# A change to a kernel

A Trainium2 kernel in raw Bass. Each change is traced through the code before it is run; then its result is given, and at the end why.

## The inputs

The reference program's inputs, by name, type and shape:

~~~text
L0_attn_x: float32 [2, 1024, 128]
L0_attn_W_qkv: float32 [384, 128]
L0_attn_b_qkv: float32 [384]
L0_ffn_gate_w: float32 [8, 128]
L0_ffn_experts_gate_up: float32 [8, 352, 128]
L0_ffn_experts_down: float32 [8, 128, 176]
L0_ffn_shared_gate_w: float32 [352, 128]
L0_ffn_shared_up_w: float32 [352, 128]
L0_ffn_shared_down_w: float32 [128, 352]
L0_ffn_shared_expert_gate_w: float32 [1, 128]
L1_attn_wq: float32 [128, 128]
L1_attn_wk: float32 [128, 128]
L1_attn_wv: float32 [128, 128]
L1_attn_wo: float32 [128, 128]
L1_ffn_ln_g: float32 [128]
L1_ffn_ln_b: float32 [128]
L1_ffn_wq: float32 [128, 128]
L1_ffn_wk: float32 [128, 128]
L1_ffn_wv: float32 [128, 128]
L1_ffn_wo: float32 [128, 128]
L1_ffn_gate_w: float32 [8, 128]
L1_ffn_w1: float32 [8, 128, 512]
L1_ffn_b1: float32 [8, 512]
L1_ffn_w2: float32 [8, 512, 128]
L1_ffn_b2: float32 [8, 128]
L2_attn_Wq: float32 [128, 128]
L2_attn_Wk: float32 [128, 128]
L2_attn_Wv: float32 [128, 128]
L2_attn_Wo: float32 [128, 128]
L2_ffn_W_fc: float32 [512, 128]
L2_ffn_ln_w: float32 [512]
L2_ffn_ln_b: float32 [512]
L2_ffn_W_proj: float32 [128, 512]
L3_attn_q_w: float32 [128, 128]
L3_attn_q_b: float32 [128]
L3_attn_k_w: float32 [128, 128]
L3_attn_k_b: float32 [128]
L3_attn_v_w: float32 [128, 128]
L3_attn_v_b: float32 [128]
L3_attn_o_w: float32 [128, 128]
L3_attn_o_b: float32 [128]
L3_attn_ln1_w: float32 [128]
L3_attn_ln1_b: float32 [128]
L3_attn_ln2_w: float32 [128]
L3_attn_ln2_b: float32 [128]
L3_attn_dec_w: float32 [128, 16]
L3_attn_dec_b: float32 [16]
L3_attn_f1_w: float32 [128, 512]
L3_attn_f1_b: float32 [512]
L3_attn_f2_w: float32 [512, 128]
L3_attn_f2_b: float32 [128]
L3_ffn_w1: float32 [512, 128]
L3_ffn_b1: float32 [512]
L3_ffn_w2: float32 [128, 512]
L3_ffn_b2: float32 [128]
~~~

## The kernel

This version passes the check below. Parts that the changes do not touch are left out, as marked.

~~~python
import struct
from collections import namedtuple
from contextlib import ExitStack
import concourse.bass as bass
from concourse import mybir
F32 = mybir.dt.float32
BF16 = mybir.dt.bfloat16
ACT = mybir.ActivationFunctionType
ALU = mybir.AluOpType
AXX = mybir.AxisListType.X
P = 128
D = 128
BATCH, SEQ = 2, 1024
TOKENS = BATCH * SEQ
TILES = TOKENS // P
CHUNK = 512
CHUNKS = TOKENS // CHUNK
TPC = CHUNK // P
# ... lines 19 to 23 left out
PAIRS = WAYS // 2
TAIL = INTER - P
FF = 512
FT = FF // P
TP = 0
# ... lines 29 to 35 left out
    def settle(self, eng, ins):
        self.done(ins)
        eng.wait_ge(self.sem, self.base + self.n)
# ... lines 39 to 41 left out
def macaron(nc, a, out):
    with ExitStack() as ctx:
# ... lines 44 to 47 left out
        def sems(tag, names):
            return Sems(nc, tag, names)
        ps = ctx.enter_context(nc.psum_tensor("ps", [P, 8, 512], F32))[:, :, :]
        x = sb("x", [P, TILES * D])
        xnT = sb("xnT", [P, TOKENS])
        res = sb("res", [P, TILES * D])
        xn = sb("xn", [P, 2, TPC, D])
# ... lines 55 to 58 left out
        shift = sb("shift", [P, CHUNKS, TPC])
        rstd = sb("rstd", [P, CHUNKS, TPC])
        rstd1 = sb("rstd1", [P, CHUNKS, TPC])
# ... lines 62 to 66 left out
        ones = sb("ones", [P, P])
# ... lines 68 to 94 left out
        class Carve:
            def __init__(self):
                self.at = 0
            def __call__(self, n, dt=F32):
                words = n if dt == F32 else n // 2
                view = arena[:, self.at:self.at + words]
                self.at += words
                assert self.at <= ARENA, self.at
                return view if dt == F32 else view.bitcast(dt)
# ... lines 104 to 112 left out
        def col(name, k=0):
            return cols[:, col_at[name] + k:col_at[name] + k + 1]
# ... lines 115 to 118 left out
        def norm_stats(dve, s, t, src, g):
            b = g % CHUNKS
            for n in range(TPC):
                last = nc.vector.bn_stats(stat[:, b, n, :], src(n))
            t.settle(dve, last)
            for n in range(TPC):
                last = nc.vector.bn_aggr(mv[:, b, n, :], stat[:, b, n, :])
            last.then_inc(s.stats, 1)
        def norm_apply(dve, s, src, dst, g):
            b = g % CHUNKS
            dve.wait_ge(s.rstd, g + 1)
            for n in range(TPC):
                last = nc.vector.tensor_scalar(dst(n), src(n), mv[:, b, n, 0:1],
                                               rstd[:, b, n:n + 1], ALU.subtract, ALU.mult)
            return last
        def norm_chunk(dve, s, t, rows_of, ch, g0=0, k0=0):
# ... lines 135 to 153 left out
        def x_rows(ch):
            return lambda n: x[:, ch * CHUNK + n * D:ch * CHUNK + (n + 1) * D]
        def res_rows(ch):
            return lambda n: res[:, ch * CHUNK + n * D:ch * CHUNK + (n + 1) * D]
# ... lines 158 to 160 left out
        def ahead_apply(dve, s, g, after, turned=CHUNKS):
# ... lines 162 to 165 left out
        def norm_gpsimd(pool, s, t, g, double=False):
            if g == 0:
                pool.sem_inc(s.rstd, 1)
                return
            rstd_gpsimd(pool, s, t, g, double)
# ... lines 171 to 184 left out
        def norm_tensor(pe, s, k, bank=TP):
            pe.wait_ge(s.xn, k + 1)
            if k:
                pe.wait_ge(s.xT, k)
            for n in range(TPC):
                last = nc.tensor.transpose(ps[:, bank, n * P:(n + 1) * P], xn[:, k % 2, n, :],
                                           ident[:, :])
            last.then_inc(s.tp, 1)
# ... lines 193 to 195 left out
        RING, FIRST_UP, Y_BANK, GATE = 5, 1, 6, 7
        LAG, HID_RING = 10, 13
        GROUPS = ((0, 1), (1, CHUNKS))
        def moe(tag, after):
# ... lines 200 to 202 left out
            sg = c(3 * CHUNK).rearrange("p (n t) -> p n t", n=3)
# ... lines 204 to 207 left out
            ex = c(TILES * 9).rearrange("p (n e) -> p n e", e=9)
# ... lines 209 to 214 left out
            wd = dram(f"{tag}_w", [CHUNKS, 9, CHUNK])
# ... lines 216 to 237 left out
            def tensor(pe):
                def up(n):
# ... lines 240 to 251 left out
                def down(n):
                    ch, i = divmod(n, ALL_HID)
                    if n == 0:
                        pe.wait_ge(s.shift, 2)
                    if i == 0 and ch:
                        pe.wait_ge(s.ycopy, ch)
                    pe.wait_ge(s.hw, n + 1)
                    nc.tensor.matmul(ps[:, Y_BANK, :], moe_dn[:, i * D:(i + 1) * D],
                                     hid[:, n % HID_RING, :], start=i == 0, stop=i == ALL_HID - 1)\
                        .then_inc(s.dn, 1)
# ... lines 262 to 276 left out
                def turn_logits(g):
                    first, end = GROUPS[g]
                    pe.wait_ge(s.gcopy, end)
                    bank = GATE if g == 0 else Y_BANK
# ... lines 281 to 319 left out
            def scalar(act):
                def copy_turned(ch):
                    act.wait_ge(s.tp, ch + 1)
                    nc.scalar.activation(xnT[:, ch * CHUNK:(ch + 1) * CHUNK], ps[:, TP, :], ACT.Copy)\
                        .then_inc(s.xT, 1)
# ... lines 325 to 375 left out
            def vector(dve):
                t = Tally(s.vec)
                def gating(g):
# ... lines 379 to 381 left out
                    bank = GATE if g == 0 else Y_BANK
# ... lines 383 to 398 left out
                    low = lower.rearrange("p (e f) -> p e f", e=8).unsqueeze(1).to_broadcast([P, m, 8, 8])
# ... lines 400 to 430 left out
                def add(ch):
# ... lines 432 to 460 left out
        def attention(tag, after, hd, full, rope, scale, double):
# ... lines 462 to 695 left out
            def tensor(pe):
                def project(ch, side):
# ... lines 698 to 700 left out
                    banks = proj_banks(ch, side)
# ... lines 702 to 765 left out
                def out_project(ch, n):
# ... lines 767 to 863 left out
                if double:
                    pe.wait_ge(s.x, CHUNKS)
                    xf = xnT.rearrange("p (m t) -> p m t", m=2)
                    def up(e):
                        for f in range(FT):
                            if e:
                                pe.wait_ge(s.gel, 4 * (e - 1) + f + 1)
                            nc.tensor.matmul(ps[:, 2 + f, 0:2 * P], w1[:, e * FF + f * P:e * FF + (f + 1) * P],
                                             xf[:, :, e * P:(e + 1) * P], start=True, stop=True)\
                                .then_inc(s.up, 1)
                    def dn(e):
# ... lines 875 to 892 left out
            def scalar(act):
                act.sem_inc(s.ex, 3)
                act.sem_inc(s.ocp, 1)
                def copy_turned(ch):
                    act.wait_ge(s.tp, ch + 1)
                    t = slice(ch * CHUNK, (ch + 1) * CHUNK)
                    if double:
                        nc.scalar.activation(xnT[:, t], ps[:, TURNED, :], ACT.Identity,
                                             bias=col("ln_b"), scale=col("ln_g")).then_inc(s.xT, 1)
                    else:
                        nc.scalar.activation(xnT[:, t], ps[:, TURNED, :], ACT.Copy).then_inc(s.xT, 1)
# ... lines 904 to 984 left out
                if double:
                    for e in range(EXPERTS):
                        for f in range(FT):
# ... lines 988 to 990 left out
                            nc.scalar.activation(hT2[:, e % 2, f, :], ps[:, 2 + f, 0:2 * P], ACT.Gelu,
                                                 bias=col("b1_l1", FT * e + f)).then_inc(s.gel, 1)
# ... lines 993 to 1064 left out
            def vector(dve):
# ... lines 1066 to 1078 left out
                def rotate(ch, side):
                    tt = slice((ch % 2) * CHUNK, (ch % 2 + 1) * CHUNK)
                    m = ch % 2
                    b0, b1 = proj_banks(ch, side)
# ... lines 1083 to 1168 left out
            return dict(early=table, sync=sync, tensor=tensor, scalar=scalar, gpsimd=gpsimd, vector=vector,
                        sems=s)
        hid2 = sb("hid2", [P, 2 * FT * 2 * P])
        def retention(tag, after):
# ... lines 1173 to 1186 left out
            HEADS = 4 * GROUP
# ... lines 1188 to 1196 left out
            def sync(sp):
                for dst, name in ((tab, "r0_tab"), (blocks, "same"), (one_of, "one_of"),
                                  (place, "place")):
                    sp.dma_start(dst, a[name]).then_inc(s.tab, 16)
# ... lines 1201 to 1292 left out
            def scalar(act):
                def copy_turned(ch):
                    act.wait_ge(s.tp, ch + 1)
                    nc.scalar.activation(xnT[:, ch * CHUNK:(ch + 1) * CHUNK], ps[:, TP, :], ACT.Copy)\
                        .then_inc(s.xT, 1)
# ... lines 1298 to 1309 left out
                def single_heads(w):
# ... lines 1311 to 1314 left out
                    for j in range(GROUP):
                        h = GROUP * g + j
                        last = nc.scalar.activation(qz[:, w % 3, j, :],
                                                    qT[:, ch * CHUNK:(ch + 1) * CHUNK], ACT.Identity,
                                                    bias=one_of[:, HEADS:HEADS + 1],
# ... lines 1320 to 1337 left out
            def vector(dve):
                t = Tally(s.vec)
                norm_chunk(dve, s, t, x_rows, 0)
                for ch in range(CHUNKS):
                    if ch + 1 < CHUNKS:
                        norm_chunk(dve, s, t, x_rows, ch + 1)
                    tt = slice((ch % 2) * CHUNK, (ch % 2 + 1) * CHUNK)
# ... lines 1345 to 1377 left out
                def add(ch):
# ... lines 1379 to 1399 left out
        def ternary_mlp(tag, after):
# ... lines 1401 to 1403 left out
            hT = c(2 * FF).rearrange("p (n f) -> p n f", n=2)
# ... lines 1405 to 1409 left out
            def tensor(pe):
                def up(n):
                    if n >= 2:
                        pe.wait_ge(s.gel, n - 1)
                    nc.tensor.matmul(ps[:, 1 + n % 2, :], xnT[:, n * P:(n + 1) * P], w2fc[:, :],
                                     start=True, stop=True).then_inc(s.up, 1)
                def turn(n):
                    pe.wait_ge(s.hn, n + 1)
                    if n >= 2:
                        pe.wait_ge(s.hT, n - 1)
# ... lines 1420 to 1423 left out
                def down(n):
                    pe.wait_ge(s.hT, n + 1)
                    if n >= 2 * TPC:
                        pe.wait_ge(s.x, n // TPC - 1)
                    for f in range(FT):
                        last = nc.tensor.matmul(ps[:, 5 + n // TPC % 2, n % TPC * P:(n % TPC + 1) * P],
                                                hT[:, n % 2, f * P:(f + 1) * P], w2pj[:, f, :],
                                                start=f == 0, stop=f == FT - 1)
                    last.then_inc(s.y, 1)
                norm_tensor(pe, s, 0)
                norm_tensor(pe, s, 1)
                for n in range(TILES + 3):
                    if n % TPC == 0 and n // TPC + 2 < CHUNKS:
                        norm_tensor(pe, s, n // TPC + 2)
                    if n < TILES:
                        pe.wait_ge(s.xT, n // TPC + 1)
# ... lines 1440 to 1444 left out
            def scalar(act):
                def copy_turned(ch):
                    act.wait_ge(s.tp, ch + 1)
                    nc.scalar.activation(xnT[:, ch * CHUNK:(ch + 1) * CHUNK], ps[:, TP, :], ACT.Copy)\
                        .then_inc(s.xT, 1)
                copy_turned(0)
                copy_turned(1)
                for n in range(TILES + 2):
                    if n % TPC == 0 and n // TPC + 2 < CHUNKS:
                        copy_turned(n // TPC + 2)
                    if n < TILES:
                        act.wait_ge(s.up, n + 1)
                        if n >= 2:
                            act.wait_ge(s.hn, n - 1)
                        nc.scalar.activation(hh[:, n % 2, :], ps[:, 1 + n % 2, :], ACT.Gelu)\
                            .then_inc(s.gel, 1)
                    if n >= 2:
# ... lines 1462 to 1470 left out
                        last.then_inc(s.hT, 1)
# ... lines 1472 to 1484 left out
            def vector(dve):
# ... lines 1486 to 1488 left out
                for n in range(TILES + 1):
                    if n % TPC == 0 and n // TPC + 2 < CHUNKS:
                        norm_chunk(dve, s, t, x_rows, n // TPC + 2)
                    if n < TILES:
                        k = n % 2
                        dve.wait_ge(s.gel, n + 1)
# ... lines 1495 to 1509 left out
            def add(dve, ch):
                dve.wait_ge(s.y, TPC * (ch + 1))
                r = slice(ch * CHUNK, (ch + 1) * CHUNK)
                nc.vector.scalar_tensor_tensor(x[:, r], ps[:, 5 + ch % 2, :], 0.5, x[:, r],
                                               ALU.mult, ALU.add).then_inc(s.x, 1)
            return dict(tensor=tensor, scalar=scalar, gpsimd=gpsimd, vector=vector, sems=s)
        def mlp_tensor(pe, s, w_in, w_out, b_row, hT):
            def up(ch):
                for f in range(FT):
                    if ch:
                        pe.wait_ge(s.gel, 4 * (ch - 1) + f + 1)
                    nc.tensor.matmul(ps[:, 1 + f, :], w_in[:, f * P:(f + 1) * P],
                                     xnT[:, ch * CHUNK:(ch + 1) * CHUNK], start=True, stop=True)\
                        .then_inc(s.up, 1)
            def down(ch):
                pe.wait_ge(s.gel, 4 * ch + 4)
                if ch >= 2:
                    pe.wait_ge(s.x, ch - 1)
                for n in range(TPC):
                    at = ps[:, 5 + ch % 2, n * P:(n + 1) * P]
                    for f in range(FT):
                        nc.tensor.matmul(at, hT[:, ch % 2, f, n * P:(n + 1) * P], w_out[:, f, :],
                                         start=f == 0, stop=False)
                    last = nc.tensor.matmul(at, ones[0:1, :], row(b_row), start=False, stop=True)
                last.then_inc(s.y, 1)
            norm_tensor(pe, s, 0)
            for ch in range(CHUNKS + 1):
                if ch + 1 < CHUNKS:
                    norm_tensor(pe, s, ch + 1)
                if ch < CHUNKS:
                    pe.wait_ge(s.xT, ch + 1)
                    up(ch)
                if ch:
                    down(ch - 1)
        def mlp_gelu(act, s, hT, bias_name, ch):
            for f in range(FT):
                act.wait_ge(s.up, 4 * ch + f + 1)
                if ch >= 2:
# ... lines 1548 to 1554 stand in the diff
            def tensor(pe):
                mlp_tensor(pe, s, w3a, w3b, ROW_L3B2, hT)
            def scalar(act):
                for ch in range(CHUNKS + 1):
                    if ch < CHUNKS:
                        act.wait_ge(s.tp, ch + 1)
                        nc.scalar.activation(xnT[:, ch * CHUNK:(ch + 1) * CHUNK], ps[:, TP, :],
                                             ACT.Copy).then_inc(s.xT, 1)
                    if ch:
                        mlp_gelu(act, s, hT, "l3w_b1", ch - 1)
# ... lines 1565 to 1570 left out
            def vector(dve):
                t = Tally(s.vec)
                norm_chunk(dve, s, t, x_rows, 0)
                norm_chunk(dve, s, t, x_rows, 1)
                for ch in range(CHUNKS):
                    if ch + 2 < CHUNKS:
                        norm_chunk(dve, s, t, x_rows, ch + 2)
                    dve.wait_ge(s.y, ch + 1)
                    r = slice(ch * CHUNK, (ch + 1) * CHUNK)
                    nc.vector.scalar_tensor_tensor(x[:, r], ps[:, 5 + ch % 2, :], 0.5,
                                                   x[:, r], ALU.mult, ALU.add).then_inc(s.x, 1)
                    if ch == 2:
# ... lines 1583 to 1641 stand in the diff
                        pe.wait_ge(s.oT, 1)
                    for h in range(2):
                        nc.tensor.matmul(ps[:, (4 if e < 8 else 6) + h, :], w,
                                         fw[:, n % 3, h * CHUNK:(h + 1) * CHUNK],
                                         start=e in (0, 8), stop=False, skip_group_check=True)
                    pe.wait_ge(s.bq, n + 1)
                    for h in range(2):
                        last = nc.tensor.matmul(ps[:, (4 if e < 8 else 6) + h, :], w,
# ... lines 1650 to 1720 stand in the diff
                        last = nc.scalar.activation(res_rows(ch)(n), x_rows(ch)(n), ACT.Identity,
# ... lines 1722 to 1738 stand in the diff
                    outer_gpsimd(pool, s, t, ch)
                    pool.wait_ge(s.rstd1, ch + 1)
                    t.settle(pool, nc.gpsimd.tensor_tensor(shift[:, ch, :], mv[:, ch, :, 0], rstd1[:, ch, :],
# ... lines 1742 to 1781 stand in the diff
                    if item:
                        v = 8 * b + item - 1
                        src = ps[:, 2 * (v % 2):2 * (v % 2) + 2, :].rearrange("p b t -> p (b t)")
                        dve.wait_ge(s.vps, v + 1)
                        nc.vector.scalar_tensor_tensor(src, src, col("l3_vb", item - 1), phk[:, bb],
                                                       ALU.add, ALU.mult).then_inc(s.kv, 1)
                        dve.wait_ge(s.kv, v + 1)
                    else:
                        src = phk[:, bb]
                    if n >= 3:
                        dve.wait_ge(s.acc, n - 2)
                    nc.vector.tensor_tensor_scan(fw[:, n % 3, :], lam[:, bb], src, 0.0,
                                                 ALU.mult, ALU.add).then_inc(s.fw, 1)
                    nc.vector.tensor_tensor_scan(
                        bw[:, n % 3, 0:SEQ - 1][:, ::-1], src[:, 1:SEQ][:, ::-1],
                        lam[:, b * SEQ + 1:(b + 1) * SEQ][:, ::-1], 0.0, ALU.add, ALU.mult)\
                        .then_inc(s.bw, 1)
                def denominators(b):
                    bb = slice(b * SEQ, (b + 1) * SEQ)
                    dve.wait_ge(s.acc, 9 * b + 1)
                    nc.vector.tensor_scalar(oT[:, bb], ps[:, 6:8, :].rearrange("p b t -> p (b t)"),
# ... lines 1803 to 1846 stand in the diff
        gam = cw(8)
        def boot_sync(sp):
            for dst, name in ((x, "x"), (ident, "ident"), (masks, "masks"), (lower, "lower"),
                              (cols[:, 0:n_cols - 4], "cols"), (rows[0:1, :], "rows"), (raw_fc, "fc2"),
                              (raw_pj, "pj2"), (raw_a, "w13"), (raw_b, "w23")):
                sp.dma_start(dst, a[name]).then_inc(boot.const, 16)
            for dst, name in ((moe_gate, "gate0"), (moe_up, "up0"), (moe_dn, "down0")):
                sp.dma_start(dst, a[name]).then_inc(moe_sem, 16)
        NBOOT = 160
        def boot_gpsimd(pool):
            pool.wait_ge(boot.bw, 1)
# ... lines 1858 to 1875 left out
        def boot_vector(dve):
            t = Tally(boot.vec)
            dve.wait_ge(boot.const, NBOOT)
            nc.vector.memset(neghalf[:, :], -0.5).then_inc(boot.bw, 1)
# ... lines 1880 to 1915 left out
            ahead_apply(dve, boot, 0, "single", 0)
        ROOT8 = 1.0 / 8.0 ** 0.5
        layers = [
            (moe, ("m0",)),
            (retention, ("a0",)),
            (moe, ("m1",)),
            (attention, ("f1", 4, True, None, 0.5, True)),
            (attention, ("a1", 8, False, "r1", ROOT8, False)),
            (attention, ("f2", 4, True, None, 0.5, True)),
# ... lines 1925 to 1931 stand in the diff
        last_sems = sems("final", "out")
        def finish_sync(sp):
            sp.dma_start(out.rearrange("(n p) d -> p n d", p=P),
                         x.rearrange("p (n d) -> p n d", d=D)).then_inc(last_sems.out, 16)
            sp.wait_ge(last_sems.out, 16)
        def run(part, ahead=None):
            loaded = [nc.alloc_semaphore(name=f"{ahead}_loaded")] if ahead in WEIGHTS else []
            def sync(sp):
                if "early" in part:
                    part["early"](sp)
                if loaded:
                    total = load_projections(sp, loaded[0], ahead)
                if "sync" in part:
                    part["sync"](sp)
                if loaded:
                    sp.wait_ge(loaded[0], total)
# ... lines 1948 to 1958 left out
            nc.clear_and_free_semaphores(list(part["sems"]) + loaded)
            nc.all_engine_barrier()
        run(dict(sync=boot_sync, tensor=boot_tensor, scalar=boot_scalar, vector=boot_vector,
                 gpsimd=boot_gpsimd, sems=boot))
        for n, (make, args) in enumerate(layers):
            after = None
            if n + 1 < len(layers):
                double = layers[n + 1][0] is lion or layers[n + 1][1][-1] is True
                after = "outer" if double else "single"
            run(make(args[0], after, *args[1:]), layers[n + 1][1][0] if after else None)
        run(dict(sync=finish_sync, sems=last_sems))
def _layout(i):
# ... lines 1971 to 1984 left out
    dn = np.asarray(i["L0_ffn_experts_down"])
    sg, su, sd = (np.asarray(i["L0_ffn_shared_" + n + "_w"]) for n in ("gate", "up", "down"))
# ... lines 1987 to 1989 left out
    up = np.zeros((UPS_, P, D), f)
    down = np.zeros((P, PAIRS * 3, D), f)
# ... lines 1992 to 2036 left out
    for k, by in (("1", by8), ("2", by8), ("f", by4)):
        o["wq" + k], o["wk" + k] = c(o["wq" + k][:, by]), c(o["wk" + k][:, by])
    o["w1_1"] = c(np.asarray(i["L1_ffn_w1"]).transpose(1, 0, 2)).reshape(D, EXPERTS * FF)
    o["w2_1"] = c(np.asarray(i["L1_ffn_w2"]).reshape(EXPERTS, FT, P, D).transpose(2, 0, 1, 3))\
        .reshape(P, EXPERTS * FT * D)
    o["fc2"] = T(i["L2_ffn_W_fc"])
    o["pj2"] = c(np.asarray(i["L2_ffn_W_proj"]).T.reshape(FT, P, D).transpose(1, 0, 2)).reshape(P, FF)
    o["w13"] = T(i["L3_ffn_w1"])
    o["w23"] = c(np.asarray(i["L3_ffn_w2"]).T.reshape(FT, P, D).transpose(1, 0, 2)).reshape(P, FF)
    o["wd3"] = c(np.asarray(i["L3_attn_dec_w"])[:, feat // hd])
# ... lines 2047 to 2053 stand in the diff
    o["sel"] = c(np.stack([same * (e_of == k)[None, :].astype(f) for k in range(8)], 1))
    b = {"b_q": bqkv[:D], "b_qs": bqkv[:D][half_perm], "b_k": bqkv[D:2 * D],
         "b_ks": bqkv[D:2 * D][half_perm], "ln_g": i["L1_ffn_ln_g"], "ln_b": i["L1_ffn_ln_b"]}
    parts = [np.asarray(b[n]).reshape(P, 1) for n in ("b_q", "b_qs", "b_k", "b_ks", "ln_g", "ln_b")]
    parts.append(np.asarray(i["L1_ffn_b1"]).reshape(EXPERTS * FT, P).T)
    for n in ("L3_ffn_b1", "L2_ffn_ln_w", "L2_ffn_ln_b", "L3_attn_f1_b"):
        parts.append(np.asarray(i[n]).reshape(FT, P).T)
    parts += [np.asarray(i[f"L3_attn_{n}_b"]).reshape(P, 1) for n in "qk"]
    parts.append(np.repeat(np.asarray(i["L3_attn_dec_b"]), 8).reshape(P, 1))
    parts.append(np.repeat(np.asarray(i["L3_attn_v_b"]).reshape(16, 8), 8, 0))
# ... lines 2064 to 2068 left out
UPS_ = 6 * PAIRS
# ... lines 2070 to 2084 left out
~~~

## The check

Each version is built for the chip and then run in the instruction-level simulator with its race detector on. The run must end, and the outputs must be finite and agree with the reference within bounds. A version can fail by a data race, a semaphore race, a deadlock, NaN or inf, wrong values, a read of memory that it has not written, or a refusal by the build. The simulator fills memory that was never written with NaN and refuses most reads of bytes that still belong to an earlier tile.

## Change 1, to the kernel above

~~~diff
--- before.py
+++ after.py
@@ -1548,7 +1548,7 @@
                     act.wait_ge(s.y, ch - 1)
                 nc.scalar.activation(hT[:, ch % 2, f, :], ps[:, 1 + f, :], ACT.Gelu,
                                      bias=col(bias_name, f)).then_inc(s.gel, 1)
-        def binary_mlp(tag, after):
+        def binary_mlp(tag, after, loads=None):
             c = Carve()
             hT = c(2 * FT * CHUNK).rearrange("p (n f t) -> p n f t", n=2, f=FT)
             s = sems(tag, "stats rstd xn tp xT vec pool up gel y x")
@@ -1583,59 +1583,81 @@
                         dve.wait_ge(s.x, 1)
                         ahead_stats(dve, s, t, CHUNKS, after)
                         ahead_apply(dve, s, CHUNKS, after)
-            return dict(tensor=tensor, scalar=scalar, gpsimd=gpsimd, vector=vector, sems=s)
+            part = dict(tensor=tensor, scalar=scalar, gpsimd=gpsimd, vector=vector, sems=s)
+            if loads:
+                part["sync"] = loads
+            return part
+        scan_weights = Carve()
+        scan_weights.at = 2 * FT * CHUNK
+        scan_sem = nc.alloc_semaphore(name="scan_weights")
+        wq3, wk3, wo3, wd3 = (scan_weights(D) for _ in range(4))
+        wv3 = scan_weights(8 * D).rearrange("p (e m) -> p e m", e=8)
+        f13 = scan_weights(FF)
+        f23 = scan_weights(FF).rearrange("p (f d) -> p f d", f=FT)
+        sel3 = scan_weights(8 * P).rearrange("p (e m) -> p e m", e=8)
+        same3 = scan_weights(P)
+        bias3 = scan_weights(2 * D).rearrange("p (k d) -> p k d", k=2)
+        SCAN_LOADS = ((wq3, "wq3"), (wk3, "wk3"), (wd3, "wd3"), (wv3, "wv3"), (same3, "same"), (sel3, "sel"),
+                      (wo3, "wo3"), (bias3, "bias3"), (f13, "f13"), (f23, "f23"))
+        def load_scan_weights(sp):
+            for dst, name in SCAN_LOADS:
+                sp.dma_start(dst, a[name]).then_inc(scan_sem, 16)
         def lion(tag, after):
             c = Carve()
-            wq, wk, wo, wd = (c(D) for _ in range(4))
-            wv = c(8 * D).rearrange("p (e m) -> p e m", e=8)
-            f1 = c(FF)
-            f2 = c(FF).rearrange("p (f d) -> p f d", f=FT)
-            sel = c(8 * P).rearrange("p (e m) -> p e m", e=8)
-            same = c(P)
+            hT = c(2 * FT * CHUNK).rearrange("p (n f t) -> p n f t", n=2, f=FT)
+            c.at = scan_weights.at
             phq = c(TOKENS)
             phk = c(TOKENS)
             lam = c(TOKENS)
-            low = c(2 * CHUNK).rearrange("p (n t) -> p n t", n=2)
+            low = c(2 * CHUNKS * CHUNK).rearrange("p (n k t) -> p n k t", n=CHUNKS, k=2)
             fw = c(3 * SEQ).rearrange("p (n t) -> p n t", n=3)
             bw = c(3 * SEQ).rearrange("p (n t) -> p n t", n=3)
             oT = c(TOKENS)
-            rowo = c(2 * D)
-            hT = c(2 * FT * CHUNK).rearrange("p (n f t) -> p n f t", n=2, f=FT)
-            s = sems(tag, "w stats rstd rstd1 shift resid xn tp xT vec pool pj mn ex vps kv fw bw fq bq acc dn oT y r up gel x")
-            def sync(sp):
-                for dst, name in ((wq, "wq3"), (wk, "wk3"), (wv, "wv3"), (wo, "wo3"), (wd, "wd3"),
-                                  (f1, "f13"), (f2, "f23"), (sel, "sel"), (same, "same")):
-                    sp.dma_start(dst, a[name]).then_inc(s.w, 16)
-                sp.dma_start(rowo[0:1, :], a["rows3"]).then_inc(s.w, 16)
-            NW = 160
+            s = sems(tag, "stats rstd rstd1 shift resid xn tp xT vec pool pj mn rl ex sg vps kv fw bw fq bq acc dn oT "
+                          "y rb r xr up gel x")
+            Q_BANK, K_BANK, D_BANK = (1, 4, 1, 4), (2, 5, 2, 5), (3, 6, 7, 3)
+            OUT_BANK, UP_BANK, DOWN_BANK = (6, 7, 4, 5), (1, 6, 7, 2), (3, 4)
             def tensor(pe):
-                pe.wait_ge(s.w, NW)
-                norm_tensor(pe, s, 0)
-                for ch in range(CHUNKS):
+                def project(ch):
                     pe.wait_ge(s.xT, ch + 1)
                     t = slice(ch * CHUNK, (ch + 1) * CHUNK)
-                    for k, w in enumerate((wq, wk, wd)):
-                        if ch:
-                            pe.wait_ge(s.ex, 3 * (ch - 1) + k + 1)
-                        nc.tensor.matmul(ps[:, 1 + k, :], w, xnT[:, t], start=True, stop=True)\
+                    for k, (w, bank) in enumerate(((wq3, Q_BANK[ch]), (wk3, K_BANK[ch]))):
+                        if ch >= 2:
+                            pe.wait_ge(s.ex, 2 * (ch - 2) + k + 1)
+                        nc.tensor.matmul(ps[:, bank, :], w, xnT[:, t], start=True, stop=True)\
                             .then_inc(s.pj, 1)
-                    if ch + 1 < CHUNKS:
-                        norm_tensor(pe, s, ch + 1)
+                    if ch == 3:
+                        pe.wait_ge(s.sg, 1)
+                    nc.tensor.matmul(ps[:, D_BANK[ch], :], wd3, xnT[:, t], start=True, stop=True)\
+                        .then_inc(s.pj, 1)
                 def value(n):
                     b, e = divmod(n, 8)
+                    if n == 0:
+                        pe.wait_ge(s.xT, CHUNKS)
+                        pe.wait_ge(s.ex, 5)
+                        pe.wait_ge(s.rl, 1)
+                    if n == 1:
+                        pe.wait_ge(s.ex, 6)
+                        pe.wait_ge(s.rl, 2)
+                        pe.wait_ge(s.sg, CHUNKS)
                     if n >= 2:
                         pe.wait_ge(s.bw, (n - 2) // 8 * 9 + (n - 2) % 8 + 2)
                     for h in range(2):
                         last = nc.tensor.matmul(ps[:, 2 * (n % 2) + h, :],
-                                                wv[:, e, :],
+                                                wv3[:, e, :],
                                                 xnT[:, b * SEQ + h * CHUNK:b * SEQ + (h + 1) * CHUNK],
                                                 start=True, stop=True)
                     last.then_inc(s.vps, 1)
                 def gather(n):
                     b, item = divmod(n, 9)
                     e = item - 1 if item else 8
-                    w = sel[:, e, :] if e < 8 else same
+                    w = sel3[:, e, :] if e < 8 else same3
                     pe.wait_ge(s.fq, n + 1)
+                    if n == 0:
+                        pe.wait_ge(s.sg, 3)
+                    if n == 1:
+                        pe.wait_ge(s.ex, 8)
+                        pe.wait_ge(s.rl, 4)
                     if b and e == 8:
                         pe.wait_ge(s.dn, 1)
                     if b and e == 0:
@@ -1650,71 +1672,119 @@
                                                 bw[:, n % 3, h * CHUNK:(h + 1) * CHUNK],
                                                 start=False, stop=e in (7, 8), skip_group_check=True)
                     last.then_inc(s.acc, 1)
-                pe.wait_ge(s.ex, 3 * CHUNKS)
+                def out_project(ch):
+                    pe.wait_ge(s.oT, (1, 1, 2, 3)[ch])
+                    if ch < 2:
+                        pe.wait_ge(s.dn, 2)
+                    for n in range(TPC):
+                        t = slice(ch * CHUNK + n * P, ch * CHUNK + (n + 1) * P)
+                        last = nc.tensor.matmul(ps[:, OUT_BANK[ch], n * P:(n + 1) * P], oT[:, t], wo3,
+                                                start=True, stop=True)
+                    last.then_inc(s.y, 1)
+                def up(ch, f):
+                    if ch:
+                        pe.wait_ge(s.gel, 4 * (ch - 1) + f + 1)
+                    elif f in (1, 2):
+                        pe.wait_ge(s.r, f)
+                    elif f == 3:
+                        pe.wait_ge(s.bw, 18)
+                    if f == 0:
+                        pe.wait_ge(s.xT, CHUNKS + ch + 1)
+                    nc.tensor.matmul(ps[:, UP_BANK[f], :], f13[:, f * P:(f + 1) * P],
+                                     xnT[:, ch * CHUNK:(ch + 1) * CHUNK], start=True, stop=True)\
+                        .then_inc(s.up, 1)
+                def down(k):
+                    pe.wait_ge(s.gel, 4 * k + 4)
+                    if k == 1:
+                        pe.wait_ge(s.r, 3)
+                    if k >= 2:
+                        pe.wait_ge(s.x, k - 1)
+                    for n in range(TPC):
+                        at = ps[:, DOWN_BANK[k % 2], n * P:(n + 1) * P]
+                        for f in range(FT):
+                            last = nc.tensor.matmul(at, hT[:, k % 2, f, n * P:(n + 1) * P], f23[:, f, :],
+                                                    start=f == 0, stop=f == FT - 1)
+                    last.then_inc(s.y, 1)
+                norm_tensor(pe, s, 0)
+                pe.wait_ge(scan_sem, 16 * len(SCAN_LOADS))
+                for ch in range(CHUNKS):
+                    project(ch)
+                    if ch + 1 < CHUNKS:
+                        norm_tensor(pe, s, ch + 1)
                 value(0)
                 value(1)
                 nv = 2
-                for n in range(18):
+                for n in range(17):
                     if n % 9 and nv < 16:
                         value(nv)
                         nv += 1
                     gather(n)
-                for ch in range(CHUNKS):
-                    if ch % 2 == 0:
-                        pe.wait_ge(s.oT, ch // 2 + 1)
-                    if ch >= 2:
-                        pe.wait_ge(s.r, ch - 1)
-                    for n in range(TPC):
-                        t = slice(ch * CHUNK + n * P, ch * CHUNK + (n + 1) * P)
-                        at = ps[:, 2 + ch % 2, n * P:(n + 1) * P]
-                        nc.tensor.matmul(at, oT[:, t], wo, start=True, stop=False)
-                        last = nc.tensor.matmul(at, ones[0:1, :], rowo[0:1, 0:D], start=False, stop=True)
-                    last.then_inc(s.y, 1)
+                    if n == 12:
+                        out_project(0)
+                        out_project(1)
+                pe.wait_ge(s.bw, 17)
                 norm_tensor(pe, s, CHUNKS)
-                for ch in range(CHUNKS + 1):
-                    if ch + 1 < CHUNKS:
-                        norm_tensor(pe, s, CHUNKS + ch + 1)
-                    if ch < CHUNKS:
-                        pe.wait_ge(s.xT, CHUNKS + ch + 1)
-                        for f in range(FT):
-                            if ch:
-                                pe.wait_ge(s.gel, 4 * (ch - 1) + f + 1)
-                            nc.tensor.matmul(ps[:, 1 + f, :], f1[:, f * P:(f + 1) * P],
-                                             xnT[:, ch * CHUNK:(ch + 1) * CHUNK], start=True, stop=True)\
-                                .then_inc(s.up, 1)
-                    if ch:
-                        k = ch - 1
-                        pe.wait_ge(s.gel, 4 * k + 4)
-                        if k >= 2:
-                            pe.wait_ge(s.x, k - 1)
-                        for n in range(TPC):
-                            at = ps[:, 5 + k % 2, n * P:(n + 1) * P]
-                            for f in range(FT):
-                                nc.tensor.matmul(at, hT[:, k % 2, f, n * P:(n + 1) * P], f2[:, f, :],
-                                                 start=f == 0, stop=False)
-                            last = nc.tensor.matmul(at, ones[0:1, :], rowo[0:1, D:2 * D], start=False,
-                                                    stop=True)
-                        last.then_inc(s.y, 1)
+                for f in range(3):
+                    up(0, f)
+                norm_tensor(pe, s, CHUNKS + 1)
+                gather(17)
+                up(0, 3)
+                for f in range(3):
+                    up(1, f)
+                out_project(2)
+                out_project(3)
+                up(1, 3)
+                down(0)
+                norm_tensor(pe, s, CHUNKS + 2)
+                down(1)
+                norm_tensor(pe, s, CHUNKS + 3)
+                for ch in range(2, CHUNKS):
+                    for f in range(FT):
+                        up(ch, f)
+                for ch in range(2, CHUNKS):
+                    down(ch)
             def scalar(act):
                 def copy_turned(k, gain, offset):
                     act.wait_ge(s.tp, k + 1)
                     t = slice(k % CHUNKS * CHUNK, (k % CHUNKS + 1) * CHUNK)
                     nc.scalar.activation(xnT[:, t], ps[:, TP, :], ACT.Identity, bias=col(offset),
                                          scale=col(gain)).then_inc(s.xT, 1)
-                copy_turned(0, "l3_g1", "l3_o1")
-                for ch in range(CHUNKS):
+                def exponent(ch, k):
                     t = slice(ch * CHUNK, (ch + 1) * CHUNK)
-                    for k, dst in enumerate((phq, phk, lam)):
-                        if k < 2:
-                            act.wait_ge(s.mn, 2 * ch + k + 1)
-                            nc.scalar.activation(dst[:, t], ps[:, 1 + k, :], ACT.Exp,
-                                                 bias=col(("l3_qb", "l3_kb")[k])).then_inc(s.ex, 1)
-                        else:
-                            act.wait_ge(s.pj, 3 * ch + 3)
-                            nc.scalar.activation(dst[:, t], ps[:, 3, :], ACT.Sigmoid,
-                                                 bias=col("l3_db")).then_inc(s.ex, 1)
-                    if ch + 1 < CHUNKS:
-                        copy_turned(ch + 1, "l3_g1", "l3_o1")
+                    if ch < 2:
+                        act.wait_ge(s.mn, 2 * ch + k + 1)
+                    else:
+                        act.wait_ge(s.pj, 3 * ch + k + 1)
+                    nc.scalar.activation((phq, phk)[k][:, t], ps[:, (Q_BANK, K_BANK)[k][ch], :], ACT.Exp,
+                                         bias=col(("l3_qb", "l3_kb")[k])).then_inc(s.ex, 1)
+                def positive(ch, k):
+                    nc.scalar.activation(low[:, ch, k, :], ps[:, (Q_BANK, K_BANK)[k][ch], :], ACT.Relu,
+                                         bias=col(("l3_qb", "l3_kb")[k])).then_inc(s.rl, 1)
+                def decay(ch):
+                    act.wait_ge(s.pj, 3 * ch + 3)
+                    nc.scalar.activation(lam[:, ch * CHUNK:(ch + 1) * CHUNK], ps[:, D_BANK[ch], :],
+                                         ACT.Sigmoid, bias=col("l3_db")).then_inc(s.sg, 1)
+                def gelu(ch, f):
+                    act.wait_ge(s.up, 4 * ch + f + 1)
+                    if ch >= 2:
+                        act.wait_ge(s.y, CHUNKS + ch - 1)
+                    nc.scalar.activation(hT[:, ch % 2, f, :], ps[:, UP_BANK[f], :], ACT.Gelu,
+                                         bias=col("l3_f1b", f)).then_inc(s.gel, 1)
+                for ch in range(2):
+                    copy_turned(ch, "l3_g1", "l3_o1")
+                    exponent(ch, 0)
+                    exponent(ch, 1)
+                copy_turned(2, "l3_g1", "l3_o1")
+                decay(0)
+                decay(1)
+                for ch in range(2, CHUNKS):
+                    for k in range(2):
+                        exponent(ch, k)
+                        positive(ch, k)
+                    if ch == 2:
+                        copy_turned(3, "l3_g1", "l3_o1")
+                decay(2)
+                decay(3)
                 for ch in range(CHUNKS):
                     act.wait_ge(s.shift, ch + 1)
                     for n in range(TPC):
@@ -1722,17 +1792,27 @@
                                                     bias=shift[:, ch, n:n + 1], scale=rstd1[:, ch, n:n + 1])
                     last.then_inc(s.resid, 1)
                 copy_turned(CHUNKS, "l3_g2", "l3_o2")
-                for ch in range(CHUNKS):
-                    if ch + 1 < CHUNKS:
-                        copy_turned(CHUNKS + ch + 1, "l3_g2", "l3_o2")
+                for f in range(3):
+                    gelu(0, f)
+                copy_turned(CHUNKS + 1, "l3_g2", "l3_o2")
+                gelu(0, 3)
+                for f in range(FT):
+                    gelu(1, f)
+                copy_turned(CHUNKS + 2, "l3_g2", "l3_o2")
+                copy_turned(CHUNKS + 3, "l3_g2", "l3_o2")
+                for ch in range(2, CHUNKS):
                     for f in range(FT):
-                        act.wait_ge(s.up, 4 * ch + f + 1)
-                        if ch >= 2:
-                            act.wait_ge(s.y, CHUNKS + ch - 1)
-                        nc.scalar.activation(hT[:, ch % 2, f, :], ps[:, 1 + f, :], ACT.Gelu,
-                                             bias=col("l3_f1b", f)).then_inc(s.gel, 1)
+                        gelu(ch, f)
             def gpsimd(pool):
                 t = Tally(s.pool)
+                def add_bias(to, k, ch):
+                    at = to[:, ch * CHUNK:(ch + 1) * CHUNK].rearrange("p (n d) -> p n d", n=TPC)
+                    return nc.gpsimd.tensor_tensor(at, at, bias3[:, k, :].unsqueeze(1).to_broadcast([P, TPC, D]),
+                                                   ALU.add)
+                def add_residual(ch):
+                    r = slice(ch * CHUNK, (ch + 1) * CHUNK)
+                    pool.wait_ge(s.r, ch + 1)
+                    nc.gpsimd.tensor_tensor(x[:, r], x[:, r], res[:, r], ALU.add).then_inc(s.xr, 1)
                 for ch in range(CHUNKS):
                     norm_gpsimd(pool, s, t, ch, True)
                 for ch in range(CHUNKS):
@@ -1742,40 +1822,66 @@
                                                            ALU.mult))
                     nc.gpsimd.tensor_scalar(shift[:, ch, :], shift[:, ch, :], -1.0, None, ALU.mult)\
                         .then_inc(s.shift, 1)
+                pool.wait_ge(scan_sem, 16 * len(SCAN_LOADS))
                 for n in range(18):
                     bb = slice(n // 9 * SEQ, (n // 9 + 1) * SEQ)
                     pool.wait_ge(s.fw, n + 1)
                     nc.gpsimd.tensor_tensor(fw[:, n % 3, :], fw[:, n % 3, :], phq[:, bb], ALU.mult)\
                         .then_inc(s.fq, 1)
-                    pool.wait_ge(s.bw, n + 1)
-                    nc.gpsimd.tensor_tensor(bw[:, n % 3, :], bw[:, n % 3, :], phq[:, bb], ALU.mult)\
-                        .then_inc(s.bq, 1)
-                for ch in range(CHUNKS):
-                    norm_gpsimd(pool, s, t, CHUNKS + ch)
+                    if n < 17:
+                        pool.wait_ge(s.bw, n + 1)
+                        nc.gpsimd.tensor_tensor(bw[:, n % 3, :], bw[:, n % 3, :], phq[:, bb], ALU.mult)\
+                            .then_inc(s.bq, 1)
+                    if 2 <= n < 2 + CHUNKS:
+                        pool.wait_ge(s.resid, n - 1)
+                        add_bias(res, 0, n - 2).then_inc(s.rb, 1)
+                    if 2 + CHUNKS <= n < 2 + 2 * CHUNKS:
+                        last = add_bias(x, 1, n - 2 - CHUNKS)
+                        if n == 1 + 2 * CHUNKS:
+                            t.settle(pool, last)
+                    if n == 13:
+                        norm_gpsimd(pool, s, t, CHUNKS)
+                        norm_gpsimd(pool, s, t, CHUNKS + 1)
+                    if n in (15, 16):
+                        add_residual(n - 15)
+                norm_gpsimd(pool, s, t, CHUNKS + 2)
+                norm_gpsimd(pool, s, t, CHUNKS + 3)
+                add_residual(2)
+                add_residual(3)
                 if after:
                     rstd_gpsimd(pool, s, t, 2 * CHUNKS, after == "outer")
             def vector(dve):
                 t = Tally(s.vec)
+                def positive(ch, k):
+                    dve.wait_ge(s.pj, 3 * ch + k + 1)
+                    nc.vector.tensor_scalar(low[:, ch, k, :], ps[:, (Q_BANK, K_BANK)[k][ch], :],
+                                            col(("l3_qb", "l3_kb")[k]), 0.0, ALU.add, ALU.max)\
+                        .then_inc(s.mn, 1)
+                def feature(ch, k):
+                    tt = slice(ch * CHUNK, (ch + 1) * CHUNK)
+                    dst = (phq, phk)[k]
+                    dve.wait_ge(s.ex, 2 * ch + k + 1)
+                    if ch >= 2:
+                        dve.wait_ge(s.rl, 2 * (ch - 2) + k + 1)
+                    return nc.vector.scalar_tensor_tensor(dst[:, tt], dst[:, tt], 1.0, low[:, ch, k, :],
+                                                          ALU.min, ALU.add)
+                def decay(ch):
+                    tt = slice(ch * CHUNK, (ch + 1) * CHUNK)
+                    dve.wait_ge(s.sg, ch + 1)
+                    return nc.vector.tensor_scalar(lam[:, tt], lam[:, tt], 1e-8, None, ALU.max)
                 norm_chunk(dve, s, t, x_rows, 0)
                 norm_chunk(dve, s, t, x_rows, 1)
-                for ch in range(CHUNKS):
-                    tt = slice(ch * CHUNK, (ch + 1) * CHUNK)
-                    for k, b in enumerate(("l3_qb", "l3_kb")):
-                        dve.wait_ge(s.pj, 3 * ch + k + 1)
-                        nc.vector.tensor_scalar(low[:, k, :], ps[:, 1 + k, :], col(b), 0.0, ALU.add,
-                                                ALU.max).then_inc(s.mn, 1)
-                    for k, dst in enumerate((phq, phk)):
-                        dve.wait_ge(s.ex, 3 * ch + k + 1)
-                        last = nc.vector.scalar_tensor_tensor(dst[:, tt], dst[:, tt], 1.0,
-                                                              low[:, k, :], ALU.min, ALU.add)
-                    if ch + 2 < CHUNKS:
-                        norm_chunk(dve, s, t, x_rows, ch + 2)
-                    dve.wait_ge(s.ex, 3 * ch + 3)
-                    t.settle(dve, nc.vector.tensor_scalar(lam[:, tt], lam[:, tt], 1e-8, None,
-                                                          ALU.max))
+                for ch in range(2):
+                    positive(ch, 0)
+                    positive(ch, 1)
+                    feature(ch, 0)
+                    feature(ch, 1)
+                    norm_chunk(dve, s, t, x_rows, ch + 2)
                 nc.vector.memset(bw[:, 0, SEQ - 1:SEQ], 0.0)
                 nc.vector.memset(bw[:, 1, SEQ - 1:SEQ], 0.0)
-                t.settle(dve, nc.vector.memset(bw[:, 2, SEQ - 1:SEQ], 0.0))
+                nc.vector.memset(bw[:, 2, SEQ - 1:SEQ], 0.0)
+                decay(0)
+                t.settle(dve, decay(1))
                 def scans(n):
                     b, item = divmod(n, 9)
                     bb = slice(b * SEQ, (b + 1) * SEQ)
@@ -1803,44 +1909,64 @@
                                             1e-6, None, ALU.max).then_inc(s.dn, 1)
                     dve.wait_ge(s.dn, b + 1)
                     t.settle(dve, nc.vector.reciprocal(oT[:, bb], oT[:, bb]))
-                def quotients(b):
-                    bb = slice(b * SEQ, (b + 1) * SEQ)
-                    dve.wait_ge(s.acc, 9 * b + 9)
-                    nc.vector.tensor_tensor(oT[:, bb], oT[:, bb],
-                                            ps[:, 4:6, :].rearrange("p b t -> p (b t)"),
+                def quotients(tt, banks, n):
+                    dve.wait_ge(s.acc, n)
+                    nc.vector.tensor_tensor(oT[:, tt], oT[:, tt], ps[:, banks, :].rearrange("p b t -> p (b t)"),
                                             ALU.mult).then_inc(s.oT, 1)
+                def add_out(ch):
+                    r = slice(ch * CHUNK, (ch + 1) * CHUNK)
+                    dve.wait_ge(s.y, ch + 1)
+                    dve.wait_ge(s.rb, ch + 1)
+                    nc.vector.tensor_tensor(res[:, r], res[:, r], ps[:, OUT_BANK[ch], :], ALU.add)\
+                        .then_inc(s.r, 1)
+                    dve.wait_ge(s.r, ch + 1)
+                    norm_stats(dve, s, t, res_rows(ch), CHUNKS + ch)
+                def second_norm(ch):
+                    k = CHUNKS + ch
+                    dve.wait_ge(s.tp, k - 1)
+                    norm_apply(dve, s, res_rows(ch), lambda n: xn[:, k % 2, n, :], k).then_inc(s.xn, 1)
                 for n in range(18):
                     scans(n)
+                    if n == 0:
+                        feature(2, 0)
+                        feature(2, 1)
+                    if n == 1:
+                        feature(3, 0)
+                        feature(3, 1)
+                    if n == 3:
+                        decay(2)
+                        t.settle(dve, decay(3))
                     if n == 9:
-                        quotients(0)
+                        quotients(slice(0, SEQ), slice(4, 6), 9)
                     if n % 9 == 2:
                         denominators(n // 9)
-                quotients(1)
+                    if n == 13:
+                        add_out(0)
+                        add_out(1)
+                    if n == 14:
+                        second_norm(0)
+                        second_norm(1)
+                dve.wait_ge(s.bw, 18)
+                nc.vector.tensor_tensor(bw[:, 17 % 3, :], bw[:, 17 % 3, :], phq[:, SEQ:2 * SEQ], ALU.mult)\
+                    .then_inc(s.bq, 1)
+                quotients(slice(2 * CHUNK, 3 * CHUNK), slice(4, 5), 18)
+                quotients(slice(3 * CHUNK, 4 * CHUNK), slice(5, 6), 18)
+                add_out(2)
+                add_out(3)
+                second_norm(2)
+                second_norm(3)
                 for ch in range(CHUNKS):
+                    dve.wait_ge(s.y, CHUNKS + ch + 1)
+                    dve.wait_ge(s.xr, ch + 1)
                     r = slice(ch * CHUNK, (ch + 1) * CHUNK)
-                    dve.wait_ge(s.y, ch + 1)
-                    dve.wait_ge(s.resid, ch + 1)
-                    nc.vector.tensor_tensor(res[:, r], res[:, r], ps[:, 2 + ch % 2, :], ALU.add)\
-                        .then_inc(s.r, 1)
-                dve.wait_ge(s.r, CHUNKS)
-                for ch in range(CHUNKS):
-                    r = slice(ch * CHUNK, (ch + 1) * CHUNK)
-                    last = nc.vector.tensor_tensor(x[:, r], x[:, r], res[:, r], ALU.add)
-                t.settle(dve, last)
-                norm_chunk(dve, s, t, res_rows, 0, CHUNKS, CHUNKS)
-                norm_chunk(dve, s, t, res_rows, 1, CHUNKS, CHUNKS)
-                for ch in range(CHUNKS):
-                    if ch + 2 < CHUNKS:
-                        norm_chunk(dve, s, t, res_rows, ch + 2, CHUNKS, CHUNKS)
-                    dve.wait_ge(s.y, CHUNKS + ch + 1)
-                    r = slice(ch * CHUNK, (ch + 1) * CHUNK)
-                    nc.vector.tensor_tensor(x[:, r], x[:, r], ps[:, 5 + ch % 2, :], ALU.add)\
+                    nc.vector.tensor_tensor(x[:, r], x[:, r], ps[:, DOWN_BANK[ch % 2], :], ALU.add)\
                         .then_inc(s.x, 1)
-                    if ch == 2:
+                    if ch == 1:
                         dve.wait_ge(s.x, 1)
                         ahead_stats(dve, s, t, 2 * CHUNKS, after)
+                    if ch == 2:
                         ahead_apply(dve, s, 2 * CHUNKS, after, 2 * CHUNKS)
-            return dict(sync=sync, tensor=tensor, scalar=scalar, gpsimd=gpsimd, vector=vector, sems=s)
+            return dict(tensor=tensor, scalar=scalar, gpsimd=gpsimd, vector=vector, sems=s)
         cw = Carve()
         raw_fc, raw_pj, raw_a, raw_b = (cw(FF) for _ in range(4))
         tmp_v, tmp_s = cw(FF), cw(FF)
@@ -1925,7 +2051,7 @@
             (ternary_mlp, ("t1",)),
             (attention, ("a2", 8, False, "r2", ROOT8, False)),
             (ternary_mlp, ("t2",)),
-            (binary_mlp, ("b1",)),
+            (binary_mlp, ("b1", load_scan_weights)),
             (lion, ("l3",)),
             (binary_mlp, ("b2",)),
         ]
@@ -2047,7 +2173,7 @@
     o["wv3"] = c(np.stack([o["wv3"][:, feat // hd * hd + k] for k in range(hd)], 1))
     o["f13"] = c(np.asarray(i["L3_attn_f1_w"]))
     o["f23"] = c(np.asarray(i["L3_attn_f2_w"]).reshape(FT, P, D).transpose(1, 0, 2))
-    o["rows3"] = np.concatenate([np.asarray(i["L3_attn_o_b"]), np.asarray(i["L3_attn_f2_b"])])[None]
+    o["bias3"] = np.tile(np.stack([np.asarray(i["L3_attn_o_b"]), np.asarray(i["L3_attn_f2_b"])])[None], (P, 1, 1))
     h_of, e_of = feat // hd, feat % hd
     same = (h_of[:, None] == h_of[None, :]).astype(f)
     o["same"] = same
~~~

### Trace

1. The hunks in diff order.
   - `binary_mlp` gains `loads` as its sync part. `scan_weights` carves weights from word 4096, with one `scan_sem` and ten DMAs.
   - `lion` layout: weights move out, `low` grows to four chunks, and `rowo` becomes `bias3`.
   - `lion` tensor: projection banks (1,4,1,4), (2,5,2,5), (3,6,7,3). Output banks are 6,7,4,5, up banks 1,6,7,2, down banks 3,4. `gather(17)` is moved late.
   - scalar: `ex` carries only exps, plus new `rl` and `sg`. Chunks 2 and 3 get Relu on ACT.
   - gpsimd: biases, residual adds (`rb`, `xr`), and `bq` only for n < 17.
   - vector: features interleaved with scans, `add_out`, `second_norm`, and the last `bq` product.
   - The layer list passes the loader, and `rows3` becomes `bias3`.

2. Do the early loads hit live data? `hT` of `binary_mlp` takes words 0 to 4096. The weights take 512+1024+512+512+1024+128+256 = 3968 words, so 4096 to 8064. The preceding layer ends in `all_engine_barrier`. Ten DMAs give 160, and PE and Pool both wait for `16 * len(SCAN_LOADS)`. The 160 is the full total, so partial completions cannot satisfy it. `bias3` is [128, 2, 128] on both sides. Closed.

3. Arena space. After 8064 come 6144, 4096, 3072, 3072 and 2048 words, ending at 26496, against 23424 before. `ARENA` is on a line left out, so the limit cannot be tested here.

4. Projection banks. Chunk 2 reuses bank 1 after `ex` 1 and bank 2 after `ex` 2. Those exps waited for `mn`, so DVE has read them too. Chunk 3 reuses banks 4 and 5 after `ex` 3 and 4, and bank 3 after `sg` 1. `value(0)` takes banks 0 and 1 after `xT` 4, `ex` 5, `rl` 1. `value(1)` takes 2 and 3 after `ex` 6, `rl` 2, `sg` 4. `gather(0)` takes 6 and 7 after `sg` 3, and `gather(1)` takes 4 and 5 after `ex` 8, `rl` 4. Every reader has a wait.

5. Does the start-up stall? ACT does copy 0, exps 0, copy 1, exps 1, copy 2, decays 0 and 1, exps and Relus 2, copy 3. PE's `project(2)` needs `xT` 3, and copy 2 precedes exps 2. `project(3)` needs `xT` 4, and copy 3 needs only transpose 3, issued after `project(2)`. No cycle appears.

6. Same-engine features. `phq` and `phk` chunks 0 and 1 are written before `t.settle(dve, decay(1))`. Chunks 2 and 3 are written at n = 0 and 1 and settled at n = 3, while the first use of batch 1 is `scans(9)`. `low` is ordered through `ex` and `rl`.

7. Output projection in mid-scan. At PE n = 12, `out_project(0)` and `(1)` take banks 6 and 7 after `oT` 1 and `dn` 2. `dn` 2 comes from DVE n = 11. `add_out(0)` at DVE n = 13 needs `y` 1 and `rb` 1. Pool issues `rb` at n = 2 to 5. `value(13)` needs `bw` 14, set by `scans(13)` before those adds. Closed without a cycle.

8. Bank 0 again. `norm_tensor(pe, s, CHUNKS)` follows `pe.wait_ge(s.bw, 17)`. The last even value is 14, consumed by scan 16, whose `bw` is 17. Bank 2 for `up(0, 3)` waits for `bw` 18, the consumer of value 15. Banks 6 and 7 wait for `r` 1 and 2. `down(0)` in bank 3 follows the same `bw` 18, and `down(1)` in bank 4 waits for `r` 3. Closed.

9. x and res on Pool. ACT has read all of x by `resid` 4, waited at Pool n = 5. The bias adds to x run at n = 6 to 9 and are settled. `add_residual` waits for `r`. DVE's final add waits for `xr`. The sum matches the old one: output bias once in res, second bias once in x.

10. The `bq` counter now has two writers. Pool performs `.then_inc(s.bq, 1)` for n = 0 to 16. DVE ends with `dve.wait_ge(s.bw, 18)` and `nc.vector.tensor_tensor(bw[:, 17 % 3, :], ...).then_inc(s.bq, 1)`. PE's gather has `pe.wait_ge(s.bq, n + 1)`. Must all 17 Pool increments precede DVE's? `bw` is incremented by DVE itself and says nothing of Pool.

11. The DVE waits before that product are followed next. `scans(17)` waits for `acc` 15, which is `gather(14)`, hence `bq` 15. It also waits for `vps` 16. `value(15)` is issued in PE trip 15 ahead of `gather(15)`, so it adds nothing about `bq` 16. `second_norm(1)` waits for `rstd` 6, produced by Pool in trip 13. No later Pool progress is required: `quotients(..., 18)`, which waits for `acc` 18, stands after the product.

12. Numbers for the bad schedule: Pool has finished `bq` 16 and is still multiplying slot 16 % 3 = 1. DVE finishes `scans(17)`, multiplies slot 2, and raises `bq` to 17. `gather(16)` waits for `bq` 17, so it passes and reads `bw` slot 1 while Pool writes it. Likewise `bq` 16 for `gather(15)` can be met by 15 Pool increments plus DVE's. Pool is the slower side: the Trainium skill's GPSIMD page puts its two-input operation at about twice VectorE's time, and trips 15 and 16 also carry `add_residual`. Engines are ordered only by semaphores, so no line closes this.

13. The tail otherwise balances. `gather(17)` needs the full 18, so it is sound by itself. `second_norm(2)` needs `tp` 5, transposes 6 and 7 follow, `gelu(2)` needs `y` 5, and `down(2)` needs `x` 1. No cycle shows.

14. Ranking: the shared `bq` counter is a structural fault, a wait that unordered increments from two engines can meet. The data race on `bw` slot 1 is its consequence. Arena size remains an unseen limit. The forecast is a semaphore race on `bq` at `gather(16)` or `gather(15)`.

Verdict before the run: it fails with a semaphore race (chance of passing: 9 in 100).

### Result

The version failed with a semaphore race.

~~~text
SemaphoreRace: DVE (I-36447) increments semaphore 123:l3_bq from 17 to 18 and is not ordered after PE (I-35792)'s wait for it >= 16, which can be met by Pool (I-36181) (incremented it to 16) and also by this update: on hardware the wait may pass after either.
~~~

## Trying a fix

Trace steps 10 to 12 found this fault. The message's wait for 16 on `l3_bq` belongs to `gather(15)`, 16 is Pool's increment in trip 15, and 17 to 18 is DVE's product for scan 17. That product needs its own counter, read only by `gather(17)`.

~~~diff
--- before.py
+++ after.py
@@ -1614,5 +1614,5 @@
             bw = c(3 * SEQ).rearrange("p (n t) -> p n t", n=3)
             oT = c(TOKENS)
-            s = sems(tag, "stats rstd rstd1 shift resid xn tp xT vec pool pj mn rl ex sg vps kv fw bw fq bq acc dn oT "
+            s = sems(tag, "stats rstd rstd1 shift resid xn tp xT vec pool pj mn rl ex sg vps kv fw bw fq bq bl acc dn oT "
                           "y rb r xr up gel x")
             Q_BANK, K_BANK, D_BANK = (1, 4, 1, 4), (2, 5, 2, 5), (3, 6, 7, 3)
@@ -1667,5 +1667,8 @@
                                          fw[:, n % 3, h * CHUNK:(h + 1) * CHUNK],
                                          start=e in (0, 8), stop=False, skip_group_check=True)
-                    pe.wait_ge(s.bq, n + 1)
+                    if n < 17:
+                        pe.wait_ge(s.bq, n + 1)
+                    else:
+                        pe.wait_ge(s.bl, 1)
                     for h in range(2):
                         last = nc.tensor.matmul(ps[:, (4 if e < 8 else 6) + h, :], w,
@@ -1949,5 +1952,5 @@
                 dve.wait_ge(s.bw, 18)
                 nc.vector.tensor_tensor(bw[:, 17 % 3, :], bw[:, 17 % 3, :], phq[:, SEQ:2 * SEQ], ALU.mult)\
-                    .then_inc(s.bq, 1)
+                    .then_inc(s.bl, 1)
                 quotients(slice(2 * CHUNK, 3 * CHUNK), slice(4, 5), 18)
                 quotients(slice(3 * CHUNK, 4 * CHUNK), slice(5, 6), 18)
~~~

Pool alone now raises `bq`, to 17, and `gather(0)` to `gather(16)` wait for 1 to 17. DVE alone raises `bl`, and `gather(17)` waits for 1, so no unordered update can meet either wait. DVE's product needs nothing from `gather(17)`, so no cycle arises. One more semaphore is allocated and likely freed with the rest. A second race in the reordered tail could have been hidden, though the bank and slot waits there balance. Chance of passing: 88 in 100.

The patched version passed the check.

The passing run confirms that the split counter removes the semaphore race and that no second fault stood behind it in the simulator; the patched version was not run on a chip. The patch cures the fault: each counter has one writer, and it gives up no overlap of the change, only one more semaphore. That this semaphore is freed with the rest can be read off the printed `nc.clear_and_free_semaphores(list(part["sems"]) + loaded)`. By the code, a wait of DVE for `bq` 17 before its product would also order its increment after Pool's, but it would hold that product back until Pool's trip 16 (not run).

## Why change 1 failed

The rule comes from the message: a wait must not be able to pass on either of two unordered increments. In the kernel before the change Pool alone made all 18 increments of `bq`, one per trip, so each threshold could be met in only one way. A chip would be exposed too: by the code, `gather(15)` could read `bw` slot 0 while Pool multiplies it, giving wrong sums (not run).

The trace in hindsight. The outcome was foreseen for the right cause. Steps 10 to 12 decided it, and they hold. The reported wait is the `gather(15)` case, on slot 15 % 3 = 0; step 12 worked `gather(16)` on slot 1 first and named the other too. The `bw` data race, its consequence, is absent from the patched version, because `bq` 16 and 17 then come only from Pool. Step 3 left the arena open, as `ARENA` is not printed. The build succeeded with the same layout, so 26496 words fit. The passing run also shows no deadlock in the order that steps 5, 7 and 13 examined.

To carry over. When the last trip of a loop's work moves to another engine but keeps incrementing the same semaphore, find the latest count that engine has provably seen, and test whether its increment could meet any earlier threshold still being waited for.
